# A change to a kernel

A Trainium2 kernel in raw Bass. Each change is traced through the code before it is run; then its result is given, and at the end why.

## The inputs

From the reference program:

~~~python
kernel_name = 'mk_conv_preact_d1_conv_nchw384_r2_1af4f1'
_drawn_inputs = setup_inputs
def setup_inputs(seed: int=0):
    np.random.seed(seed)
    _w = jnp.asarray
    def _rec_inputs():
        import jax
        import jax.numpy as jnp
        _gk = jax.random.key(seed)
        x = -0.0003483 + 1 * jax.random.normal(jax.random.fold_in(_gk, 1), (16, 192, 48, 48), jnp.float32)
        return x
    x = _rec_inputs()
    def _L0_conv_setup():
        import jax, jax.numpy as jnp
        import numpy as np
        EPS = 1e-12
        key = jax.random.key(seed)
        k1, k2, k3 = jax.random.split(key, 3)
        b, c, H, W = (16, 192, 48, 48)
        heads = 8
        x = jax.random.normal(k1, (b, c, H, W), dtype=jnp.float32)
        w_qkv = jax.random.normal(k2, (c, 3 * c), dtype=jnp.float32) / np.sqrt(c)
        temperature = jnp.ones((1, heads, 1, 1), dtype=jnp.float32)
        w_out = jax.random.normal(k3, (c, c), dtype=jnp.float32) / np.sqrt(c)
        b_out = jnp.zeros((c,), dtype=jnp.float32)
        return {'x': x, 'w_qkv': w_qkv, 'temperature': temperature, 'w_out': w_out, 'b_out': b_out}
    _L0_conv_all = _L0_conv_setup()
    _L0_conv_in = {k: v for k, v in _L0_conv_all.items() if k in ('w_qkv', 'temperature', 'w_out', 'b_out')}
    del _L0_conv_all
    return {'x': x, 'L0_conv_w_qkv': _L0_conv_in['w_qkv'], 'L0_conv_temperature': _L0_conv_in['temperature'], 'L0_conv_w_out': _L0_conv_in['w_out'], 'L0_conv_b_out': _L0_conv_in['b_out']}
def setup_inputs(seed=0):
    import zlib
    import numpy as np
    out = dict(_drawn_inputs(seed))
    spreads = {'L0_conv_temperature': (1.0, 0.2), 'L0_conv_b_out': (0.0, 0.1)}
    factors = {}
    for name, (base, spread) in spreads.items():
        noise = np.random.default_rng([zlib.crc32(name.encode()), seed]).standard_normal(out[name].shape)
        drawn = base * np.exp(spread * noise) if base else spread * noise
        out[name] = jnp.asarray(drawn.astype(out[name].dtype))
    for name, factor in factors.items():
        out[name] = (out[name] * factor).astype(out[name].dtype)
    return out
~~~

## The kernel

This version passes the check below. Parts that the changes do not touch are left out, as marked.

~~~python
from contextlib import ExitStack
import numpy as np
import concourse.bass as bass
from concourse import mybir
ALU = mybir.AluOpType
ACT = mybir.ActivationFunctionType
F32 = mybir.dt.float32
F16 = mybir.dt.float16
BF16 = mybir.dt.bfloat16
AX_X = mybir.AxisListType.X
P = 128
HEADS = 8
# ... lines 13 to 17 left out
RING = 4
LOAD_LAG = 2
AHEAD = 3
XN_RING = 3
GN_COL = 400
X_SCALE = 1 / 8
M_SCALE = 8.0
W_SCALE = 16.0
A_SCALE = 16.0
NORM_FACTOR = W_SCALE * X_SCALE ** 2
LOGIT_FACTOR = NORM_FACTOR / (W_SCALE ** 2 * X_SCALE ** 2)
# ... lines 29 to 47 stand in the diff
POOL_SECONDS = (3, 5)
# ... lines 49 to 58 stand in the diff
    B, C, H, W = x.shape
    N = H * W
    D = C // HEADS
    C1 = C - P
    PAIRS = B // 2
    SLOTS = N // P
    HC = C // 2
    NH = HEADS // 2
    GROUPS = 3
# ... lines 68 to 74 stand in the diff
    NB = N // BW
    MINIS = [(t, s) for s in range(NB) for t in (0, 2, 1)]
    FIRST = [(t, g) for t in (1, 0, 2) for g in range(GROUPS)]
    WHOLE = 12
    HIGH_BY_VECTOR = (8, 11)
    BY_POOL = [k for k, (t, s) in enumerate(MINIS) if t == 0 or (t == 2 and s in POOL_SECONDS)]
    BY_VECTOR = [k for k in range(len(MINIS)) if k not in BY_POOL]
    assert (SLOTS + NO) % RING == 0 and NO % RING == SLOTS % RING
    assert C == 192 and GW % P == 0 and SLOTS % 6 == 0 and PAIRS % 2 == 0
    x_d = x.rearrange("b c h w -> b c (h w)")
    o_d = out.rearrange("b c h w -> b c (h w)")
    with ExitStack() as ctx:
        def sb(name, shape, dt=F32):
            return ctx.enter_context(nc.sbuf_tensor(name, shape, dt))
        def sem(name):
            return ctx.enter_context(nc.semaphore(name))
        x_sb = sb("x_sb", [P, NX * TILE])
        h_sb = sb("h_sb", [P, 2, 3, N], F16)
        l_sb = sb("l_sb", [P, 2, 3, N], F16)
        hl = sb("hl", [P, 2, N], F16)
        xn = sb("xn", [P, XN_RING, GW])
        tok = sb("tok", [P, TOK_RING, 2, 384], F16)
        w0 = sb("w0", [P, 3 * C])
        w1 = sb("w1", [P, 3 * C])
        wh0 = sb("wh0", [P, 2 * C], F16)
        wl0 = sb("wl0", [P, 2 * C], F16)
        wh1 = sb("wh1", [P, 2 * C], F16)
        wl1 = sb("wl1", [P, 2 * C], F16)
# ... lines 103 to 112 left out
        wo = sb("wo", [HC, 2, C])
# ... lines 114 to 129 left out
        q16 = sb("q16", [P, 2, 2, 256], F16)
# ... lines 131 to 143 left out
        mh0 = sb("mh0", [P, 2, C], F16)
        ml0 = sb("ml0", [P, 2, C], F16)
        mh1 = sb("mh1", [P, 2, C], F16)
        ml1 = sb("ml1", [P, 3, P], F16)
        g_ps = ctx.enter_context(nc.psum_tensor("g_ps", [P, 2, 512], F32))
        s_ps = ctx.enter_context(nc.psum_tensor("s_ps", [P, 2, 512], F32))
        u_ps = ctx.enter_context(nc.psum_tensor("u_ps", [P, RING, 512], F32))
        z_ps = s_ps[:, 1, 0:C].bitcast(F16)
        def slot_ps(j):
            return u_ps[:, j % RING, 0:384].bitcast(F16)
        def slot_words(j):
            return u_ps[:, j % RING, 0:384]
        def block_ps(n):
            return u_ps[:, (SLOTS + n) % RING, 0:BW]
        qk_ps = s_ps[0:HC, :, 0:2 * C].rearrange("p b (j s c) -> p b j s c", j=2, s=2)
        kk_ps = g_ps[0:HC, 0, 0:2 * C].rearrange("p (b j c) -> p b j c", b=2, j=2)
        lz = s_ps[0:HC, 0, 4 * HC:5 * HC].rearrange("p (a d) -> p a d", a=4)
        ez = s_ps[0:HC, 1, 4 * HC:5 * HC].rearrange("p (a d) -> p a d", a=4)
        am = s_ps[0:HC, 1, 0:4 * HC].rearrange("p (a g d) -> p a g d", a=4, g=NH)
        def sums_ps(first):
            return s_ps[:, 1, GN_COL:GN_COL + 18] if first else u_ps[:, (SLOTS + SUMS_AT + 3) % RING, GN_COL:GN_COL + 18]
        c_group = sem("c_group")
        c_small = sem("c_small")
        c_in = sem("c_in")
# ... lines 168 to 174 stand in the diff
        stat = sem("stat")
        gn_mm = sem("gn_mm")
        gstep = sem("gstep")
        norm = sem("norm")
        h_ok = sem("h_ok")
        xn_ok = sem("xn_ok")
        h0_ok = sem("h0_ok")
        xn0_pool = sem("xn0_pool")
        l0_pool = sem("l0_pool")
# ... lines 184 to 201 left out
        t_mm = sem("t_mm")
        th_ok = sem("th_ok")
# ... lines 204 to 216 left out
        vh_ok = sem("vh_ok")
        vl_ok = sem("vl_ok")
        m_mm = sem("m_mm")
        mh_ok = sem("mh_ok")
        ml_ok = sem("ml_ok")
        out_mm = sem("out_mm")
        out_ok = sem("out_ok")
        STAT, GVAR, NORM, DIAG, SOFT, ATTN = 6, 4, 2, 3, 5, 6
        def high_count(k):
# ... lines 226 to 231 stand in the diff
        class Chain:
            def __init__(self, eng, s, base, length):
                self.eng, self.s, self.base, self.length, self.n = eng, s, base, length, 0
            def then(self, ins):
                ins.then_inc(self.s, 1)
                self.n += 1
                assert self.n <= self.length
                if self.n < self.length:
                    self.eng.wait_ge(self.s, self.base + self.n)
        def xcol(q, t, c, n):
            return x_sb[:, bass.ds((q % NX) * TILE + t * N + c, n)]
        def for_pairs(eng, step):
            for p in range(-1, PAIRS):
                step(p)
        def hooks(p, first, usual, last, last_step):
            at_end = isinstance(p, int) and p == last_step
            return first if isinstance(p, int) and p < 0 else last if at_end else usual
        block = ctx.enter_context(nc.Block())
        @block.sync
        def _(sp):
            def fixed(v):
                return v if isinstance(v, int) else sp.snap(v)
            def places(q):
                return [[fixed((q % NX) * TILE + t * N + g * GW) for t in range(3)] for g in range(GROUPS)]
            def images(q):
                return [fixed(2 * q + b) for b in (0, 1)]
            def ends(at, image, dram, t, c, n):
                rows = [(slice(0, P), slice(0, P), t // 2)] if t != 1 else \
                    [(slice(C1 * b, C1 * b + C1), slice(P, C), b) for b in (0, 1)]
                return [(x_sb[part, bass.ds(at[t], n)],
                         dram[bass.ds(image[b], 1), chan, c:c + n].rearrange("o c n -> (o c) n")) for part, chan, b in rows]
            def load(at, image, par, t, g):
                for chip, dram in ends(at[g], image, x_d, t, g * GW, GW):
                    sp.dma_start(chip, dram).then_inc(x_in[t][g][par], 16)
            def load_lower(g):
                chip, dram = ends(places(0)[g], images(0), x_d, 1, g * GW, GW)[0]
                sp.dma_start(chip, dram).then_inc(x_in[1][g][0], 16)
            def copy_parts(par, g):
                cols = slice(g * GW, g * GW + GW)
                for b in (0, 1):
                    for i, part in enumerate((h_sb, l_sb)):
                        sp.dma_start(hl[C1 * i:C1 * i + C1, b, cols], part[C1 * b:C1 * b + C1, par, 1, cols]
                                     ).then_inc(hl_in[g], 16)
            def step(p, par, more):
# ... lines 276 to 294 stand in the diff
                    sp.dma_start(grp[:, :, :].rearrange("p a m -> p (a m)"), groups.bitcast(BF16)).then_inc(c_group, 16)
                    sp.dma_start(id16[:, :], ident16).then_inc(c_group, 16)
                    sp.dma_start(id32[:, :], ident).then_inc(c_group, 16)
                if q == 1:
                    sp.dma_start(w0[:, :], w_qkv[0:P, :]).then_inc(c_in, 16)
                    sp.dma_start(w1[0:C1, :], w_qkv[P:C, :]).then_inc(c_in, 16)
                    sp.dma_start(w1[C1:P, :], w_qkv[P:C, :]).then_inc(c_in, 16)
                    sp.dma_start(wo[:, :, :], w_out.rearrange("(j p) c -> p j c", j=2)).then_inc(c_in, 16)
                if q == 2:
                    sp.dma_start(mask[:, :], headmask).then_inc(c_small, 16)
                    with nc.allow_non_contiguous_dma(reason="biases and temperatures, once"):
                        sp.dma_start(bias[:, 0:1], b_out[0:P].rearrange("(p o) -> p o", o=1)).then_inc(c_small, 16)
                        sp.dma_start(bias[0:C1, 1:2], b_out[P:C].rearrange("(p o) -> p o", o=1)).then_inc(c_small, 16)
                        sp.dma_start(bias[C1:P, 1:2], b_out[P:C].rearrange("(p o) -> p o", o=1)).then_inc(c_small, 16)
                        t_d = temperature.rearrange("a (j g) b c -> (a b c g) j", j=2)
                        for g in range(NH):
                            sp.dma_start(tmp2[g * D:g * D + D, :], t_d[g:g + 1, :].to_broadcast([D, 2])).then_inc(c_small, 16)
                    sp.wait_ge(bn_done, 3)
                for t, g in FIRST if q == 0 else CHUNKS:
                    if q == 0 and t == 1:
                        load_lower(g)
                    else:
                        load(places(q), images(q), q % 2, t, g)
            for g in range(GROUPS):
                sp.wait_ge(l0_vec, sum(k < 6 * g + 6 for k in BY_VECTOR))
# ... lines 320 to 327 stand in the diff
                pool.wait_ge(norm, NORM)
                for n, k in enumerate(BY_POOL):
                    t, part = MINIS[k]
                    cols, at = slice(part * BW, part * BW + BW), xn[:, n % XN_RING, 0:BW]
                    nc.gpsimd.tensor_scalar(at, xcol(0, t, part * BW, BW), rb[:, 0, 0, t:t + 1], rb[:, 0, 1, t:t + 1],
                                            ALU.mult, ALU.add).then_inc(xn0_pool, 1)
                    pool.wait_ge(xn0_pool, n + 1)
                    pool.wait_ge(h0_ok, high_count(k))
                    nc.gpsimd.tensor_tensor(l_sb[:, 0, t, cols], at, h_sb[:, 0, t, cols], ALU.subtract).then_inc(l0_pool, 1)
            def lows(terms, base, length):
                ch = Chain(pool, low_ok, base, length)
                for dst, src, hi, at in terms:
                    ch.then(nc.gpsimd.tensor_scalar(at, src, W_SCALE, None, ALU.mult))
                    ch.then(nc.gpsimd.tensor_tensor(dst, at, hi, ALU.subtract))
            def low_constants():
                pool.wait_ge(high_ok, 1)
                qk, upper, lower = slice(0, 2 * C), slice(0, C1), slice(C1, P)
                lows(((wl0[:, :], w0[:, qk], wh0[:, :], xn[:, 0, 0:2 * C]),
                      (wl1[upper, :], w1[upper, qk], wh1[upper, :], xn[upper, 1, 0:2 * C]),
                      (wml[upper, 0, :], w1[upper, qk], wmh[upper, 0, :], xn[upper, 2, 0:2 * C]),
                      (wml[lower, 1, :], w1[lower, qk], wmh[lower, 1, :], xn[lower, 0, 0:2 * C])), 0, 8)
# ... lines 349 to 354 left out
            def split(q, par, cs):
                for c in cs:
                    t, g = CHUNKS[c]
                    cols = slice(g * GW, g * GW + GW)
                    pool.wait_ge(h_ok, (q - 1) * NC_ + c + 1)
                    pool.wait_ge(xn_ok, (q - 1) * NC_ + c + 1)
                    nc.gpsimd.tensor_tensor(l_sb[:, par, t, cols], xn[:, c % XN_RING, :], h_sb[:, par, t, cols],
                                            ALU.subtract).then_inc(l_ok, 1)
            def group_power(q, par):
# ... lines 364 to 367 left out
                need(pool, h_ok, (q - 2) * NC_)
                ch = Chain(pool, norm, q * NORM, NORM)
                ch.then(nc.gpsimd.tensor_scalar(rb[:, par, 0, :], grs[:, :], X_SCALE, None, ALU.mult))
                ch.then(nc.gpsimd.tensor_tensor(rb[:, par, 1, :], nmean[:, :], rb[:, par, 0, :], ALU.mult))
# ... lines 372 to 378 left out
            def step(p, par=None, half=None):
                first = isinstance(p, int) and p < 0
                par = p % 2 if isinstance(p, int) else par
# ... lines 382 to 385 left out
                more, norm_next = (not isinstance(p, int) or p + k < PAIRS for k in (1, 2))
# ... lines 387 to 398 left out
        def _(act):
            for g in range(GROUPS):
                act.dma_start(x_sb[C1:P, N + g * GW:N + g * GW + GW],
                              x_d[1:2, P:C, g * GW:g * GW + GW].rearrange("o c n -> (o c) n")).then_inc(x_in[1][g][0], 16)
            def chunk_value(q, par, c):
# ... lines 404 to 409 left out
                nc.scalar.activation(xn[:, c % XN_RING, :], xcol(q, t, g * GW, GW), ACT.Identity,
                                     bias=rb[:, par, 1, t:t + 1], scale=rb[:, par, 0, t:t + 1]).then_inc(xn_ok, 1)
            def chunk_high(q, par, c):
                t, g = CHUNKS[c]
                nc.scalar.activation(h_sb[:, par, t, g * GW:g * GW + GW], xcol(q, t, g * GW, GW), ACT.Identity,
                                     bias=rb[:, par, 1, t:t + 1], scale=rb[:, par, 0, t:t + 1]).then_inc(h_ok, 1)
# ... lines 416 to 420 left out
            def high_constants():
# ... lines 422 to 426 left out
                for b in (0, 1):
                    r = slice(C1 * b, C1 * b + C1)
                    nc.scalar.mul(wmh[r, b, :], w1[r, qk], W_SCALE)
                nc.scalar.mul(woh[:, :, 0:C], wo[:, :, :], W_SCALE)
                nc.scalar.mul(woh[:, :, C:C + P], wo[:, :, 0:P], W_SCALE).then_inc(high_ok, 1)
            def split(q, par, what):
                t, g = CHUNKS[int(str(what)[-1])]
                if str(what)[0] != "x" and t == 0:
                    need(act, out_mm, (q - 2) * NO + (g + 1) * NO // GROUPS)
                if not isinstance(what, str) or what[0] == "x":
                    chunk_value(q, par, int(str(what)[-1]))
                if not isinstance(what, str) or what[0] == "h":
                    chunk_high(q, par, int(str(what)[-1]))
            def to_tok(q, j):
                act.wait_ge(tr_mm, q * SLOTS + j + 1)
                need(act, gram_mm, q * SLOTS + j + 1 - TOK_RING)
                nc.scalar.copy(tok[:, j % TOK_RING, :, :].rearrange("p b n -> p (b n)").bitcast(F32), slot_words(j)
                               ).then_inc(tok_a, 1)
            def exp(q):
                act.wait_ge(soft, (q + 1) * SOFT)
                nc.scalar.activation(ez[:, :, :], lz[:, :, :], ACT.Exp).then_inc(exp_ok, 1)
            def high_v(q):
                for b in (0, 1):
                    act.wait_ge(v_mm, 2 * q + b + 1)
                    nc.scalar.copy(vh[:, b, :], s_ps[0:HC, b, 0:2 * C]).then_inc(vh_ok, 1)
            def high_m(q):
                act.wait_ge(m_mm, 2 * q + 1)
                nc.scalar.mul(mh0[:, :, :].rearrange("p b c -> p (b c)"), s_ps[:, 0, 0:2 * C], M_EVAC).then_inc(mh_ok, 1)
                act.wait_ge(m_mm, 2 * q + 2)
                for b in (0, 1):
                    r = slice(C1 * b, C1 * b + C1)
                    ins = nc.scalar.mul(mh1[r, b, :], s_ps[r, 1, 0:C], M_EVAC)
                ins.then_inc(mh_ok, 1)
                act.wait_ge(mh_ok, 3 * q + 2)
                for b in (0, 1):
                    ins = nc.scalar.copy(mh1[C1 * (1 - b):C1 * (1 - b) + C1, b, :], mh1[C1 * b:C1 * b + C1, b, :])
                ins.then_inc(mh_ok, 1)
            def small_gram(q):
                act.wait_ge(gram_mm, (q + 1) * SLOTS)
                for b in (0, 1):
                    nc.scalar.copy(e16[:, b, :], g_ps[:, b, G_C:512]).then_inc(e_ok, 1)
            def high_gram(q):
                for b in (0, 1):
                    act.wait_ge(gfull, 2 * q + b + 1)
# ... lines 471 to 477 stand in the diff
            def of_chunk(what):
                return isinstance(what, int) or what[0] in "xh"
            def step(p, par=None, half=None):
                first = isinstance(p, int) and p < 0
                loop = not isinstance(p, int)
                par = p % 2 if not loop else par
                gram, small, norm_next = loop or p + 1 < PAIRS, not first, loop or p + 2 < PAIRS
                if first:
                    high_constants()
# ... lines 487 to 489 left out
                for j in range(SLOTS):
                    if gram:
                        to_tok(p + 1, j)
                    for what in hooks(p, FIRST_ACT_A, ACT_A, LAST_ACT_A, PAIRS - 1).get(j, ()):
                        if first:
                            first_high(what)
                        elif of_chunk(what):
                            if gram:
                                split(p + 1, 1 - par, what)
                        elif small:
                            small_steps[what](p)
                if gram:
                    small_gram(p + 1)
                    high_gram(p + 1)
                for what in hooks(p, FIRST_ACT_B, ACT_B, LAST_ACT_B, PAIRS - 2):
                    if of_chunk(what):
                        if norm_next:
                            split(p + 2, par, what)
                    elif gram:
# ... lines 509 to 511 left out
        def _(dve):
            V = nc.vector
            V.memset(minus_half[:, :], -0.5).then_inc(out_ok, NO)
            V.memset(wl1[C1:P, :], 0.0)
            for z in (wmh, wml):
                V.memset(z[C1:P, 0, :], 0.0)
                V.memset(z[0:C1, 1, :], 0.0)
            V.memset(ml1[:, :, :], 0.0).then_inc(fills, 1)
            qk = slice(0, 2 * C)
# ... lines 521 to 540 left out
            def first_low(i):
# ... lines 542 to 544 left out
                if BY_VECTOR[i] in HIGH_BY_VECTOR:
                    V.tensor_copy(h_sb[:, 0, t, cols], s_ps[:, i % 2, 0:BW]).then_inc(h0_vec, 1)
# ... lines 547 to 572 left out
            def group_variance(q, first):
# ... lines 574 to 581 left out
                dve.wait_ge(gstep, (q + 1) * GVAR)
                V.tensor_scalar(nmean[:, :], gsum[:, :, 0], -1.0, None, ALU.mult)
                V.tensor_scalar(gvar[:, :], gvar[:, :], GN_EPS, GN_EPS, ALU.add, ALU.max).then_inc(var_ok, 1)
            def norms(q):
# ... lines 586 to 592 left out
            def spread(q):
# ... lines 594 to 597 left out
            def softmax_in(q):
# ... lines 599 to 601 left out
                ch.then(V.tensor_tensor(lg[:, :, :], s_ps[0:HC, 0, 0:4 * HC].rearrange("p (a c) -> p a c", a=4),
# ... lines 603 to 621 left out
            def low_v(q):
                for b in (0, 1):
                    dve.wait_ge(vh_ok, 2 * q + b + 1)
                    V.tensor_tensor(vl[:, b, :], s_ps[0:HC, b, 0:2 * C], vh[:, b, :], ALU.subtract).then_inc(vl_ok, 1)
            def lowm(dst, src, hi):
                return V.scalar_tensor_tensor(out=dst, in0=src, scalar=M_EVAC, in1=hi, op0=ALU.mult, op1=ALU.subtract)
            def low_m0(q):
                dve.wait_ge(mh_ok, 3 * q + 1)
                lowm(ml0[:, :, :].rearrange("p b c -> p (b c)"), s_ps[:, 0, 0:2 * C],
                     mh0[:, :, :].rearrange("p b c -> p (b c)")).then_inc(ml_ok, 1)
            def low_m1(q):
                dve.wait_ge(mh_ok, 3 * q + 2)
                l1 = ml1[:, :, :].rearrange("p t c -> p (t c)")
                lowm(l1[0:C1, 0:C], s_ps[0:C1, 1, 0:C], mh1[0:C1, 0, :])
                lowm(l1[C1:P, C:2 * C], s_ps[C1:P, 1, 0:C], mh1[C1:P, 1, :]).then_inc(ml_ok, 1)
            def low_gram(q):
                for b in (0, 1):
                    dve.wait_ge(gh_ok, 2 * q + b + 1)
                    V.tensor_tensor(q16[:, b, 1, :], g_ps[:, b, 0:256], q16[:, b, 0, :], ALU.subtract
                                    ).then_inc(gl_ok, 1)
            def z_copy(q):
                dve.wait_ge(z_mm, q + 1)
# ... lines 644 to 650 stand in the diff
                dve.wait_ge(out_mm, q * NO + n + 1)
                xs = xcol(q, t, c, w)
                V.scalar_tensor_tensor(out=xs, in0=block_ps(n), scalar=bias[:, t:t + 1], in1=xs,
                                       op0=ALU.add, op1=ALU.add).then_inc(out_ok, 1)
            small_steps = {"gram": low_gram, "z": z_copy, "t0": lambda q: low_t(q, 0), "t1": lambda q: low_t(q, 1),
                           "t2": lambda q: low_t(q, 2), "norms": norms, "spread": spread, "soft_in": softmax_in,
                           "soft_out": softmax_out, "v": low_v, "m0": low_m0, "m1": low_m1}
            def step(p):
                first, gram, small, norm_next = p < 0, p + 1 < PAIRS, p >= 0, p + 2 < PAIRS
                now = [(p + 2, k) for k in range(0 if first else BN_EARLY, 3 * NB)] if norm_next else []
                later = [(p + 3, k) for k in range(BN_EARLY)] if p + 3 < PAIRS else []
                def pieces(todo, count):
                    for _ in range(count if todo else 0):
                        piece(*todo.pop(0))
                def norm_step(what):
                    if what == "var":
# ... lines 667 to 669 left out
                if first:
                    order = [CHUNKS.index(chunk) * 2 + i for chunk in FIRST for i in (0, 1)]
                    for n, k in enumerate(order):
# ... lines 673 to 684 left out
                for j in range(SLOTS):
                    for what in hooks(p, FIRST_VEC_A, VEC_A, LAST_VEC_A, PAIRS - 1).get(j, ()):
                        if what == "stats":
                            if norm_next:
                                norm_step(what)
                        elif what == "bn":
                            pieces(now, 1)
                        elif what == "wv":
# ... lines 693 to 713 left out
        def _(pe):
            def mm(dst, lhs, rhs, start, stop=False):
                return nc.tensor.matmul(dst, lhs, rhs, start=start, stop=stop, skip_group_check=True)
            def transpose_wv():
                pe.wait_ge(c_in, 64)
                pe.wait_ge(l0_vec, len(BY_VECTOR))
                for j in (0, 1):
                    cols = slice(2 * C + HC * j, 2 * C + HC * j + HC)
                    nc.tensor.transpose(s_ps[0:HC, 0, C * j:C * j + P], w0[:, cols], id32[:, :])
                    last = nc.tensor.transpose(s_ps[0:HC, 0, C * j + P:C * j + C], w1[0:C1, cols], id32[0:C1, 0:C1])
                last.then_inc(wv_tr, 1)
            def group_sums(q, first):
                pe.wait_ge(stat, (q + 1) * STAT)
                if not first:
                    pe.wait_ge(out_ok, (q - 1) * NO + SUMS_AT)
                dst_ps = sums_ps(first)
                for dst, srcs in ((0, ((0, 0), (1, 4))), (1, ((1, 1), (0, 2), (2, 3))), (2, ((2, 0), (1, 5)))):
                    for k, (src, g) in enumerate(srcs):
                        last = mm(dst_ps[:, 6 * dst:6 * dst + 6], grp[:, g, :],
                                  parts[:, :, src, :], k == 0, k == len(srcs) - 1)
                last.then_inc(gn_mm, 1)
            def in_tok(q, j):
                pe.wait_ge(tok_a, q * SLOTS + j + 1)
            def transposes(q, par, j):
# ... lines 738 to 746 left out
                elif q > 0 and j * P % GW == 0:
                    pe.wait_ge(h_ok, (q - 1) * NC_ + 3 * (j * P // GW) + 3)
                    pe.wait_ge(l_ok, (q - 1) * NC_ + 3 * (j * P // GW) + 3)
                bank = slot_ps(j).rearrange("p (b n) -> p b n", b=2)
                px = slice(P * j, P * j + P)
                for b in (0, 1):
                    nc.tensor.transpose(bank[:, b, 0:P], h_sb[:, par, 2 * b, px], id16[:, :])
                    nc.tensor.transpose(bank[:, b, 256:384], l_sb[:, par, 2 * b, px], id16[:, :])
                nc.tensor.transpose(bank[:, :, P:P + C1], h_sb[:, par, 1, px], id16[:, :])
                nc.tensor.transpose(bank[:, :, P + C1:P + 2 * C1], l_sb[:, par, 1, px], id16[:, :]).then_inc(tr_mm, 1)
            def gram(q, j):
                in_tok(q, j)
                if j == 0:
                    need(pe, tl_ok, 3 * q)
                    need(pe, diag, (q - 1) * DIAG + 1)
                first, end = j == 0, j == SLOTS - 1
                for b in (0, 1):
                    s = tok[:, j % TOK_RING, b, :]
                    bank = g_ps[:, b, :]
                    mm(bank.rearrange("p (r c) -> p r c", r=2)[:, :, 0:C], s[:, 0:P], s[:, 0:384], first)
                    mm(bank[:, G_C:G_C + C1], s[:, P:256], s[:, P:C], False)
                    last = mm(bank[:, G_B:G_B + C1], s[:, 256:384], s[:, P:C], False)
                last.then_inc(gram_mm, 1)
            def finish_gram(q):
                def wide(bank, e, end):
                    mm(bank[:, 0:P], e[:, 128:256], id16[:, :], False)
                    mm(bank[:, 0:P], id16[:, :], e[:, 128:256], False)
                    mm(bank[:, P:C], id16[:, :], e[:, 64:128], False)
                    return mm(bank[:, P:C], id16[:, :], e[:, 256:320], False, end)
                def corner(bank, e, end):
                    mm(bank[0:C1, G_C:G_C + C1], e[C1:P, 0:C1], id16[C1:P, C1:P], False)
                    return mm(bank[0:C1, G_C:G_C + C1], id16[C1:P, C1:P], e[C1:P, 0:C1], False, end)
                for b, parts_ in ((0, (wide, corner)), (1, (corner, wide))):
                    pe.wait_ge(e_ok, 2 * q + b + 1)
                    parts_[0](g_ps[:, b, :], e16[:, b, :], False)
                    parts_[1](g_ps[:, b, :], e16[:, b, :], True).then_inc(gfull, 1)
            def gram_weights(q, ready):
                z = z16
                if q == 0:
                    if not ready:
                        pe.wait_ge(wv_ok, 2)
                        pe.wait_ge(high_ok, 1)
                    pe.wait_ge(low_ok, 4 if ready else 2)
                if not ready:
# ... lines 791 to 817 stand in the diff
                for b, i, rows in corners:
                    nc.tensor.transpose(z_ps[rows, C * b:C * b + P], q16[:, b, i, P:C], id16[:, :])
                for b, i, rows in corners:
                    last = nc.tensor.transpose(z_ps[rows, C * b + P:C * b + C], q16[0:C1, b, i, C:256], id16[0:C1, 0:C1])
                last.then_inc(z_mm, 1)
            def scores(q):
                pe.wait_ge(tl_ok, 3 * q + 3)
                if q == 0:
                    pe.wait_ge(low_ok, 8)
                for b in (0, 1):
                    for j in (0, 1):
                        qc = slice(HC * j, HC * j + HC)
                        kc = slice(C + HC * j, C + HC * j + HC)
                        for dst, lc, rc in ((qk_ps[:, b, j, :, :], qc, None), (kk_ps[:, b, j, :], kc, kc)):
                            def cols(w):
                                return w[:, rc] if rc else w.rearrange("p (s c) -> p s c", s=2)[:, :, qc]
                            terms = [(tq[:, b, 0, lc], wh0[:, :]), (tq[:, b, 1, lc], wh0[:, :]), (tq[:, b, 0, lc], wl0[:, :]),
                                     (tq[:, 2, 0, lc], wmh[:, b, :]), (tq[:, 2, 1, lc], wmh[:, b, :]),
                                     (tq[:, 2, 0, lc], wml[:, b, :])]
                            for k, (lhs, w) in enumerate(terms):
                                last = mm(dst, lhs, cols(w), k == 0, k == 5)
                last.then_inc(s_mm, 1)
            def flip(q):
                pe.wait_ge(qk_ok, q + 1)
                for a in range(4):
                    last = nc.tensor.transpose(s_ps[0:HC, 0, HC * a:HC * a + HC], qk_s[:, a, :], id32[0:HC, 0:HC])
                last.then_inc(flip_mm, 1)
            def attn_values(q):
                pe.wait_ge(attn, (q + 1) * ATTN)
                for b in (0, 1):
                    for j in (0, 1):
                        a_hi, a_lo = (ax[:, i, 2 * b + j, :, :].rearrange("p g d -> p (g d)") for i in (0, 1))
                        dst = s_ps[0:HC, b, C * j:C * j + C]
                        mm(dst, a_hi, wvh[:, j, :], True)
                        mm(dst, a_hi, wvl[:, j, :], False)
                        last = mm(dst, a_lo, wvh[:, j, :], False, True)
                    last.then_inc(v_mm, 1)
            def folded_weights(q):
# ... lines 856 to 858 left out
                for b in (0, 1):
                    for j in (0, 1):
                        c0 = C * j
                        dst = s_ps[:, 0, C * b:C * b + C]
                        mm(dst, vh[:, b, c0:c0 + P], woh[:, j, 0:C], j == 0)
                        mm(dst, vh[:, b, c0:c0 + P], wol[:, j, 0:C], False)
                        last = mm(dst, vl[:, b, c0:c0 + P], woh[:, j, 0:C], False, j == 1)
                last.then_inc(m_mm, 1)
                for j in (0, 1):
                    for k in range(3):
                        for b in (0, 1):
                            v, wo = ((vh, woh), (vh, wol), (vl, woh))[k]
# ... lines 871 to 911 stand in the diff
            def step(p, par=None, half=None):
                first = isinstance(p, int) and p < 0
                loop = not isinstance(p, int)
                par = p % 2 if not loop else par
                if first:
                    pe.wait_ge(c_group, 48)
                    group_sums(0, True)
                more, small, norm_next = loop or p + 1 < PAIRS, not first, loop or p + 2 < PAIRS
                if more:
                    for j in range(AHEAD):
                        transposes(p + 1, 1 - par, j)
                for j in range(SLOTS):
                    if more:
                        gram(p + 1, j)
                        if j + AHEAD < SLOTS:
                            transposes(p + 1, 1 - par, j + AHEAD)
                    for what in hooks(p, FIRST_PE_A, PE_A, LAST_PE_A, PAIRS - 1).get(j, ()):
                        if what == "sums":
                            if norm_next:
                                group_sums(p + 2, first)
                        elif what == "wv":
                            transpose_wv()
                        elif small:
# ... lines 935 to 949 stand in the diff
    channel = [np.arange(P), P + np.arange(P) % C1, np.arange(P)]
    image = [np.zeros(P, int), np.arange(P) // C1, np.ones(P, int)]
    grp = np.zeros((P, 6, P), np.float32)
    for n, (src, dst) in enumerate(((0, 0), (1, 1), (0, 1), (2, 1), (1, 0), (1, 2))):
        grp[:, n, :] = ((channel[src] // CG)[:, None] == (channel[dst] // CG)[None]) & \
            (image[src][:, None] == image[dst][None])
    head = np.arange(C // 2) // (C // HEADS)
    return {"ident": np.eye(P, dtype=np.float32), "ident16": np.eye(P, dtype=np.float16),
            "groups": (grp.reshape(P, 6 * P).view(np.uint32) >> 16).astype(np.uint16),
# ... lines 959 to 961 left out
def kernel(**inputs):
# ... lines 963 to 973 left out
    for i, (shape, dtype) in enumerate(_OUTS):
# ... lines 975 to 980 left out
~~~

## The check

Each version is built for the chip and then run in the instruction-level simulator with its race detector on. The run must end, and the outputs must be finite and agree with the reference within bounds. A version can fail by a data race, a semaphore race, a deadlock, NaN or inf, wrong values, a read of memory that it has not written, or a refusal by the build. The simulator fills memory that was never written with NaN and refuses most reads of bytes that still belong to an earlier tile.

## Change 1, to the kernel above

~~~diff
--- before.py
+++ after.py
@@ -29,19 +29,19 @@
 M_EVAC = M_SCALE / (W_SCALE ** 2 * A_SCALE)
 G_C, G_HL, G_B = 192, 256, 448
 PE_A = {0: ["flip"], 8: ["v"], 11: ["m"]}
-PE_B = {0: ["gram"], 2: ["sums"], 4: ["w0"], 6: ["w1"], 12: ["scores"]}
+PE_B = {0: ["gram"], 2: ["sums"], "in 4": ["w0"], "in 7": ["w1"], 12: ["scores"]}
 ACT_A = {0: ["h6"], 2: ["h7"], 4: ["x8"], 6: ["exp", "h8"], 11: ["v"], 14: ["m"]}
-ACT_B = ["x0", "t0", "t1", "t2", "h0", 1, 2, 3, 4, 5, "x6", "x7"]
+ACT_B = ["x0", "t2", "t0", "t1", "h0", 1, 2, 3, 4, 5, "x6", "x7"]
 POOL_B = ["power", 0, 1, 2, 3, 4, "norms", 5, 6, 7, 8]
 VEC_A = {0: ["soft_in"], 3: ["soft_out"], 7: ["v"], 11: ["m0"], 13: ["m1"], 17: ["stats"]}
-VEC_B = {0: ["gram"], 2: ["var"], 4: ["z"], 6: ["t0", "t1", "t2"], 12: ["norms"], 17: ["spread", "bn", "bn", "bn", "bn"]}
+VEC_B = {0: ["gram"], 2: ["var"], 3: ["z"], 5: ["t2"], 7: ["t0", "t1"], 12: ["norms"], 17: ["spread", "bn", "bn", "bn", "bn"]}
 FIRST_PE_A = {14: ["wv"]}
 FIRST_PE_B = {0: ["gram", "sums"], 2: ["w0"], 7: ["w1", "scores"]}
 FIRST_ACT_A = {1: [6, 7], 2: [9], 3: [10], 4: [12], 5: [13], 6: [14]}
-FIRST_ACT_B = [0, "x1", "t0", "t1", "t2", "h1", 2, 3, 4, 5, "x6", "x7"]
+FIRST_ACT_B = [0, "x1", "t2", "t0", "t1", "h1", 2, 3, 4, 5, "x6", "x7"]
 FIRST_POOL_B = ["power", 0, 1, 2, 3, 4, "norms", 5, 6, 7, 8]
 FIRST_VEC_A = {17: ["bn"] * 7 + ["stats", "wv"]}
-FIRST_VEC_B = {0: ["gram", "var", "z", "t0", "t1"], 1: ["t2", "bn", "bn", "wo", "norms", "spread", "bn", "bn"]}
+FIRST_VEC_B = {0: ["gram", "var", "z", "t2", "t0"], 1: ["t1", "bn", "bn", "wo", "norms", "spread", "bn", "bn"]}
 FIRST_BN = (0, 2, 2, 2, 1)
 BN_A = {1: 2, 5: 4, 9: 6, 11: 2}
 BN_EARLY = 4
@@ -49,10 +49,10 @@
 LAST_PE_A = {0: ["m"]}
 LAST_PE_B = {0: ["gram"], 2: ["w0"], 3: ["w1"], 5: ["scores"], 10: ["flip"], 16: ["v"]}
 LAST_ACT_A = {0: ["m"]}
-LAST_ACT_B = ["t0", "t1", "t2", "exp", "v"]
+LAST_ACT_B = ["t2", "t0", "t1", "exp", "v"]
 LAST_POOL_B = ["norms"]
 LAST_VEC_A = {0: ["m0", "m1"]}
-LAST_VEC_B = {0: ["gram"], 2: ["z"], 3: ["t0", "t1", "t2"], 5: ["norms"], 8: ["spread"], 10: ["soft_in"], 12: ["soft_out"],
+LAST_VEC_B = {0: ["gram"], 2: ["z"], 3: ["t2", "t0", "t1"], 5: ["norms"], 8: ["spread"], 10: ["soft_in"], 12: ["soft_out"],
               15: ["v"]}
 SUMS_AT = next(n for n, what in PE_B.items() if "sums" in what)
 def preact_attention(nc, x, w_qkv, temperature, w_out, b_out, ident, ident16, groups, headmask, out):
@@ -68,7 +68,8 @@
     GW = N // GROUPS
     BW = GW // 2
     TILE = 3 * N
-    OUTS = [(t, g * GW + k * BW) for g in range(GROUPS) for t in (0, 2, 1) for k in (0, 1)]
+    ROWS = [(t, g) for g in range(GROUPS) for t in ((1, 0, 2) if g == 1 else (0, 2, 1))]
+    OUTS = [(t, g * GW + k * BW) for t, g in ROWS for k in (0, 1)]
     NO = len(OUTS)
     CHUNKS = [(t, g) for g in range(GROUPS) for t in (0, 2, 1)]
     NC_ = len(CHUNKS)
@@ -168,7 +169,7 @@
         fills = sem("fills")
         wv_tr = sem("wv_tr")
         x_in = [[[sem(f"x_in{t}_{g}_{m}") for m in (0, 1)] for g in range(GROUPS)] for t in range(3)]
-        stored = [sem(f"stored{t}") for t in range(3)]
+        stored = [[sem(f"stored{t}_{g}") for g in range(GROUPS)] for t in range(3)]
         hl_in = [sem(f"hl_in{g}") for g in range(GROUPS)]
         bn_done = sem("bn_done")
         aggr = sem("aggr")
@@ -226,6 +227,7 @@
             if k < WHOLE:
                 return k + 1 - sum(n <= k for n in HIGH_BY_VECTOR)
             return WHOLE - len(HIGH_BY_VECTOR) + (k - WHOLE) % 3 + 1
+        T_AT = (2, 3, 1)
         def need(eng, s, value):
             if not isinstance(value, int) or value > 0:
                 eng.wait_ge(s, value)
@@ -276,19 +278,19 @@
                 at, image, done = places(p), images(p), [fixed((p + 1) * NO + 2 * k + 2) for k in range(NC_)]
                 image_in = images(p + NX)
                 halves = [fixed(p * NC_ + 3 * g + 3) for g in range(GROUPS)]
-                landed = [fixed((p * GROUPS + g + 1) * (32 if t == 1 else 16)) for t, g in CHUNKS]
+                landed = [fixed((p + 1) * (32 if t == 1 else 16)) for t, g in ROWS]
                 for k in range(NC_ + LOAD_LAG):
                     if k < NC_:
-                        t, g = CHUNKS[k]
+                        t, g = ROWS[k]
                         sp.wait_ge(out_ok, done[k])
                         for chip, dram in ends(at[g], image, o_d, t, g * GW, GW):
-                            sp.dma_start(dram, chip).then_inc(stored[t], 16)
-                        if t == 1 and not (isinstance(p, int) and p + 1 == PAIRS):
+                            sp.dma_start(dram, chip).then_inc(stored[t][g], 16)
+                        if k % 3 == 2 and not (isinstance(p, int) and p + 1 == PAIRS):
                             sp.wait_ge(l_ok, halves[g])
                             copy_parts(1 - par, g)
                     if more and k >= LOAD_LAG:
-                        t, g = CHUNKS[k - LOAD_LAG]
-                        sp.wait_ge(stored[t], landed[k - LOAD_LAG])
+                        t, g = ROWS[k - LOAD_LAG]
+                        sp.wait_ge(stored[t][g], landed[k - LOAD_LAG])
                         load(at, image_in, 1 - par, t, g)
             for q in range(NX):
                 if q == 1:
@@ -320,8 +322,8 @@
                 copy_parts(0, g)
             for p in range(PAIRS):
                 step(p, p % 2, p + NX < PAIRS)
-            for t in range(3):
-                sp.wait_ge(stored[t], PAIRS * GROUPS * (32 if t == 1 else 16))
+            for t, g in ROWS:
+                sp.wait_ge(stored[t][g], PAIRS * (32 if t == 1 else 16))
         @block.gpsimd
         def _(pool):
             def first_split():
@@ -471,7 +473,7 @@
                     nc.scalar.copy(q16[:, b, 0, :], g_ps[:, b, 0:256]).then_inc(gh_ok, 1)
             def high_t(q, k):
                 src = g_ps[:, k, :] if k < 2 else s_ps[:, 0, :]
-                act.wait_ge(t_mm, 3 * q + k + 1)
+                act.wait_ge(t_mm, 3 * q + T_AT[k])
                 nc.scalar.copy(tq[:, k, 0, :], src[:, 0:2 * C]).then_inc(th_ok, 1)
             small_steps = {"t0": lambda q: high_t(q, 0), "t1": lambda q: high_t(q, 1), "t2": lambda q: high_t(q, 2),
                            "exp": exp, "v": high_v, "m": high_m}
@@ -644,7 +646,7 @@
                 V.tensor_copy(z16[:, :, :].rearrange("p b c -> p (b c)"), z_ps).then_inc(z_ok, 1)
             def low_t(q, k):
                 src = g_ps[:, k, :] if k < 2 else s_ps[:, 0, :]
-                dve.wait_ge(th_ok, 3 * q + k + 1)
+                dve.wait_ge(th_ok, 3 * q + T_AT[k])
                 V.tensor_tensor(tq[:, k, 1, :], src[:, 0:2 * C], tq[:, k, 0, :], ALU.subtract).then_inc(tl_ok, 1)
             def result(q, n):
                 (t, c), w = OUTS[n], BW
@@ -791,27 +793,34 @@
                     pe.wait_ge(gl_ok, 2 * q + 2)
                 else:
                     pe.wait_ge(z_ok, q + 1)
-                for b in (0, 1):
-                    dst = g_ps[:, b, 0:2 * C]
-                    hi, lo = (q16[:, b, i, 0:P] for i in (0, 1))
+                def whole_rows():
+                    for b in (0, 1):
+                        dst = g_ps[:, b, 0:2 * C]
+                        hi, lo = (q16[:, b, i, 0:P] for i in (0, 1))
+                        if not ready:
+                            mm(dst, hi, wh0[:, :], True)
+                            mm(dst, hi, wl0[:, :], False)
+                            mm(dst, lo, wh0[:, :], False)
+                        else:
+                            mm(dst, z[:, b, 0:P], wh1[:, :], False)
+                            mm(dst, z[:, b, 0:P], wl1[:, :], False, True).then_inc(t_mm, 1)
+                def shared_rows():
                     if not ready:
-                        mm(dst, hi, wh0[:, :], True)
-                        mm(dst, hi, wl0[:, :], False)
-                        mm(dst, lo, wh0[:, :], False)
-                    else:
-                        mm(dst, z[:, b, 0:P], wh1[:, :], False)
-                        mm(dst, z[:, b, 0:P], wl1[:, :], False, True).then_inc(t_mm, 1)
-                if not ready:
-                    need(pe, ml_ok, 2 * q)
-                for k in (range(3, 5) if ready else range(3)):
-                    for b in (0, 1):
-                        dst = s_ps[C1 * b:C1 * b + C1, 0, 0:2 * C]
-                        hi, lo = (q16[:, b, i, P:C] for i in (0, 1))
-                        lhs, rhs = ((hi, wh0), (hi, wl0), (lo, wh0), (z[:, b, P:C], wh1), (z[:, b, P:C], wl1))[k]
-                        last = mm(dst, lhs, rhs[:, :], k == 0, k == 4)
+                        need(pe, ml_ok, 2 * q)
+                    for k in (range(3, 5) if ready else range(3)):
+                        for b in (0, 1):
+                            dst = s_ps[C1 * b:C1 * b + C1, 0, 0:2 * C]
+                            hi, lo = (q16[:, b, i, P:C] for i in (0, 1))
+                            lhs, rhs = ((hi, wh0), (hi, wl0), (lo, wh0), (z[:, b, P:C], wh1), (z[:, b, P:C], wl1))[k]
+                            last = mm(dst, lhs, rhs[:, :], k == 0, k == 4)
+                    if ready:
+                        last.then_inc(t_mm, 1)
                 if ready:
-                    last.then_inc(t_mm, 1)
+                    shared_rows()
+                    whole_rows()
                     return
+                whole_rows()
+                shared_rows()
                 if q == 0:
                     pe.wait_ge(gstep, GVAR + 1)
                 corners = [(b, i, slice(C1 * i, C1 * i + C1)) for b in (0, 1) for i in (0, 1)]
@@ -871,41 +880,60 @@
                             last = mm(s_ps[C1 * b:C1 * b + C1, 1, 0:C], v[:, b, C * j + P:C * j + C],
                                       wo[:, j, P * b:P * b + C], j == 0 and k == 0, j == 1 and k == 2)
                 last.then_inc(m_mm, 1)
-            def result(q, par, n, sums):
+            def result(q, par, n, sums, between):
                 (t, c), w = OUTS[n], BW
+                h, l = (a[:, par, :, :] for a in (h_sb, l_sb))
+                def bank_free(n):
+                    if n >= RING:
+                        pe.wait_ge(out_ok, (q + 1) * NO + n - RING + 1)
+                    elif isinstance(q, int) and q == PAIRS - 1:
+                        pe.wait_ge(out_ok, q * NO + NO - RING + (n + SLOTS) % RING + 1)
+                def lower_weights(n, start):
+                    at = OUTS[n][1]
+                    return mm(block_ps(n), ml1[:, 1, :], h[:, 1, at:at + w], start, not start)
+                def two_halves(start):
+                    dst = block_ps(n)
+                    for b in (0, 1):
+                        mm(dst[C1 * b:C1 * b + C1, :], mh1[:, b, P - P * b:C - P * b], hl[:, b, c:c + w], start)
+                    for k, (m, a) in enumerate(((mh0, h), (mh0, l), (ml0, h))):
+                        for b in (0, 1):
+                            last = mm(dst[C1 * b:C1 * b + C1, :], m[:, b, P:C], a[:, 2 * b, c:c + w], False,
+                                      k == 2 and not start)
+                    return last
                 if n == 0:
                     pe.wait_ge(ml_ok, 2 * q + 2)
                     pe.wait_ge(mh_ok, 3 * q + 3)
-                if n >= RING:
-                    pe.wait_ge(out_ok, (q + 1) * NO + n - RING + 1)
-                elif isinstance(q, int) and q == PAIRS - 1:
-                    pe.wait_ge(out_ok, q * NO + NO - RING + (n + SLOTS) % RING + 1)
-                if sums:
-                    pe.wait_ge(gstep, (q + 2) * GVAR + 1)
+                if n not in (5, 17):
+                    bank_free(n)
                 if n % (NO // GROUPS) == 0:
                     pe.wait_ge(hl_in[n // (NO // GROUPS)], (q + 1) * 64)
-                dst = block_ps(n)
-                h, l = (a[:, par, :, c:c + w] for a in (h_sb, l_sb))
                 if t != 1:
-                    b = t // 2
-                    mm(dst, mh0[:, b, 0:P], h[:, t, :], True)
-                    mm(dst, mh0[:, b, 0:P], l[:, t, :], False)
-                    mm(dst, mh1[:, b, C1 * b:C1 * b + P], hl[:, b, c:c + w], False)
-                    mm(dst, ml0[:, b, 0:P], h[:, t, :], False)
-                    mm(dst, ml1[:, t, :], h[:, 1, :], False, True).then_inc(out_mm, 1)
+                    b, dst, x = t // 2, block_ps(n), slice(c, c + w)
+                    mm(dst, mh0[:, b, 0:P], h[:, t, x], True)
+                    mm(dst, mh0[:, b, 0:P], l[:, t, x], False)
+                    mm(dst, mh1[:, b, C1 * b:C1 * b + P], hl[:, b, x], False)
+                    mm(dst, ml0[:, b, 0:P], h[:, t, x], False)
+                    mm(dst, ml1[:, t, :], h[:, 1, x], False, True).then_inc(out_mm, 1)
+                elif n in (4, 16):
+                    lower_weights(n, True)
+                    bank_free(n + 1)
+                    if sums:
+                        pe.wait_ge(gstep, (q + 2) * GVAR + 1)
+                    if n == 4:
+                        lower_weights(n + 1, True)
+                    between()
+                    two_halves(False).then_inc(out_mm, 1)
+                elif n == 5:
+                    two_halves(False).then_inc(out_mm, 1)
+                elif n == 17:
+                    two_halves(True)
+                    lower_weights(n, False).then_inc(out_mm, 1)
                 else:
-                    whole_first = n % 2 == 0
-                    if whole_first:
-                        mm(dst, ml1[:, 1, :], h[:, 1, :], True)
-                    for b in (0, 1):
-                        mm(dst[C1 * b:C1 * b + C1, :], mh1[:, b, P - P * b:C - P * b], hl[:, b, c:c + w], not whole_first)
-                    for k, (m, a) in enumerate(((mh0, h), (mh0, l), (ml0, h))):
-                        for b in (0, 1):
-                            last = mm(dst[C1 * b:C1 * b + C1, :], m[:, b, P:C], a[:, 2 * b, :], False,
-                                      whole_first and k == 2)
-                    if not whole_first:
-                        last = mm(dst, ml1[:, 1, :], h[:, 1, :], False, True)
-                    last.then_inc(out_mm, 1)
+                    two_halves(True)
+                    if n == 7:
+                        between()
+                        for k in (6, 7):
+                            lower_weights(k, False).then_inc(out_mm, 1)
             small_steps = {"gram": finish_gram, "w0": lambda q: gram_weights(q, False),
                            "w1": lambda q: gram_weights(q, True), "scores": scores, "flip": flip,
                            "v": attn_values, "m": folded_weights}
@@ -935,15 +963,18 @@
                             small_steps[what](p)
                 if first:
                     pe.wait_ge(fills, 1)
-                for n in range(NO):
-                    if small:
-                        result(p, par, n, norm_next and n == SUMS_AT + 3)
-                    for what in hooks(p, FIRST_PE_B, PE_B, LAST_PE_B, PAIRS - 2).get(n, ()):
+                table = hooks(p, FIRST_PE_B, PE_B, LAST_PE_B, PAIRS - 2)
+                def steps_at(place):
+                    for what in table.get(place, ()):
                         if what == "sums":
                             if norm_next:
                                 group_sums(p + 2, first)
                         elif more:
                             small_steps[what](p + 1)
+                for n in range(NO):
+                    if small:
+                        result(p, par, n, norm_next and n == SUMS_AT + 2, lambda: steps_at(f"in {n}"))
+                    steps_at(n)
             for_pairs(pe, step)
 def constants():
     C, C1 = 192, 64
~~~

### Trace

1. Hunks in order.
 - Tables: `w0`/`w1` move to keys `"in 4"` and `"in 7"`. The `t` steps become t2, t0, t1 on ACT and DVE. DVE `z` moves to 3, t2 to 5, t0/t1 to 7.
 - `ROWS`/`OUTS`: group 1 puts t=1 first.
 - `stored` becomes 3x3 semaphores.
 - `T_AT = (2, 3, 1)` is new.
 - SP step: stores, `landed` and reloads follow `ROWS`; `copy_parts` is keyed on `k % 3 == 2`; the final waits change.
 - `high_t`/`low_t`: thresholds on `t_mm`, `th_ok`.
 - `gram_weights`: split into `whole_rows`/`shared_rows`, with the shared rows first when ready (g_ps, s_ps bank 0).
 - `result`: t=1 blocks share `ml1[:, 1]` over two ring banks, with `between`.
 - PE step: `steps_at`, and `sums` passed at `SUMS_AT + 2`.

2. Numbers. N = 2304, GW = 768, BW = 384, NO = 18, SLOTS = 18, RING = 4, PAIRS = 8. `SUMS_AT` scans the dict in order; key 2 holds "sums", so it is 2. The string keys do no arithmetic.
 `OUTS`: n=4,5 are (1,g0); 6,7 are (1,g1); 8,9 are (0,g1); 10,11 are (2,g1); 16,17 are (1,g2). Ring bank is (18+n)%4: n=4→2, 5→3, 6→0, 7→1, 16→2, 17→3.
 The t=1 cases 4, 5, 6, 7, 16, 17 each have a branch, and every other n takes `t != 1`.

3. Does each t=1 block get all its products and a correct first flag?
 - n=4: `lower_weights(4, True)` starts 128 partitions, then `two_halves(False)` adds eight matmuls.
 - n=5: `lower_weights(n + 1, True)` is issued in trip 4, and `two_halves(False)` in trip 5.
 - n=6: `two_halves(True)` in trip 6. Trip 7 does the same for 7, then `for k in (6, 7)` adds the lower weights with `at = OUTS[n][1]`, so each uses its own columns.
 - n=16 starts with lower weights; n=17 runs `two_halves(True)`, then `lower_weights(n, False)`.
 In `two_halves(True)` each half starts at partitions 0-63 or 64-127. The PSUM page of the Trainium skill says the first-matmul clear covers the bank times the written 32-partition quadrants, so the halves do not clear each other. The later 128-partition matmul finds bits set everywhere and adds. No sum is lost.

4. Can another start hit an open bank? Blocks 4 and 5 are open in banks 2 and 3 while `w0` runs; `w0` writes g_ps, s_ps bank 0 and z_ps (s_ps bank 1). Blocks 6 and 7 are open in banks 0 and 1 while `w1` writes s_ps bank 0 and g_ps. `group_sums` uses u_ps bank (18+5)%4 = 3, columns 400-417, but is issued at place 2, before block 5 opens. Separate banks, and for the sums the issue order, close this.

5. Does block 5 wait for the sums to be read? Its start writes bank 3, from which DVE reads the sums. In trip 4, `bank_free(n + 1)` waits `out_ok >= (q+1)*18+2`, so block 1 has been evacuated. Then `if sums: pe.wait_ge(gstep, (q + 2) * GVAR + 1)` runs, with `sums` true at n == 4, before `lower_weights(n + 1, True)`. The wait moved together with the first write of bank 3. Trip 5 skips `bank_free`, but trip 4 performed it. Likewise trip 16 performs 17's: `out_ok >= (q+1)*18+14`.
 For pair 7, n<4 takes the other arm with unchanged numbers; 4 and 5 take the first arm.

6. Do out_mm counts match DVE's `out_mm >= q*NO+n+1`? Trips 0-5 give one each, trip 6 gives none, trip 7 gives two with 6 before 7, and the rest one each: 18 total. The TensorE page states that matmuls complete in program order, so count 7 means block 6.

7. Deadlock in a middle step, p=2: PE trip 4 needs out_ok for blocks 0 and 1 plus a gstep from pair 4's variance, which DVE runs at place 2. DVE `z` at 3 waits `z_mm` from `w0`, issued in PE trip 4 after those waits. `w0` waits `gl_ok`, done by DVE at place 0. No cycle.
 DVE t2 at 5 waits th_ok, then ACT waits t_mm, from `w1` inside PE trip 7. PE reaches that after `bank_free(6)` (three blocks) and `bank_free(7)` (four). Whether DVE hooks run just before or after the block of the same number, four results are done by then. `w1` also needs `z_ok`, given at place 3. DVE blocks 6 and 7 need the lower weights that follow `w1`, which waits on nothing from DVE beyond z.
 DVE t0, t1 at 7 need t_mm 2 and 3, both from `w1`. `scores` at 12 waits tl_ok 3q+3; `bank_free(12)` needs nine results, and block 8 follows t1. Closed.

8. First and last steps. At p=-1 `small` is false and `result` is not called; `FIRST_PE_B` has integer keys, so no `w0` is lost. At p=6 `LAST_PE_B` has integer keys 2, 3, 5, and the `in` lookups find nothing. DVE z at 2 and t steps at 3 follow `w0` at 2 and `w1` at 3, while PE trip 5 still reaches `scores`. At p=7 the table is `PE_B`, but `elif more` is false and sums need `norm_next`. The lambda over `n` is called within its own trip.

9. t ordering. `w1` gives t_mm 1 on the shared rows (k=2), 2 on g_ps bank 0 (k=0), 3 on bank 1 (k=1). `T_AT = (2, 3, 1)` indexed by k gives exactly that. All three ACT tables run t2, t0, t1, so th_ok counts the same way; DVE follows the same order in every table, t1 falling at place 1 in the first. ACT reading s_ps bank 0 overlaps PE writing g_ps, and ACT reading g_ps bank 0 overlaps PE writing bank 1, so no collision. `scores` overwrites both only after all three tl_ok. In `w1` the sums resume with k=3,4 without a start, and the bits of `w0` remain: nothing between issues a start in s_ps bank 0 or g_ps.

10. Is overwriting h_sb, l_sb or hl still guarded? ACT waits `out_mm >= (q-2)*NO + (g+1)*6` at the t=0 chunk of each group. Group 1 is still n=6..11, and every read of its columns in `result`, lower weights included, belongs to those blocks. Pool waits h_ok before l_sb. For hl, SP's `copy_parts` at k=2, 5, 8 follows `out_ok >= (p+1)*18+2k+2`, meaning six, twelve or eighteen blocks. PE waits `hl_in[1]` at n=6, before `two_halves(True)`. Testing t == 1 would have copied at k=3, too early; the diff's `k % 3 == 2` avoids that.

11. Stores and reloads. `done[k]` matches `ROWS[k]`, whose blocks are n=2k, 2k+1. One visit adds 16, or 32 for t=1, to `stored[t][g]`; the reload waits `(p+1)*` that. The next pair's store on that semaphore is issued by the same SP queue after the wait, so later increments cannot meet it. In the last three pairs several stores may be in flight, but the only wait left is the full total, 128 or 256. Reload indexes 3-5 precede the k=8 `l_ok` wait, as group 1 did. Six semaphores are added; the total cannot be formed.

12. The riskiest access is block 5's early start in bank 3, which the sums share. It is closed by `pe.wait_ge(gstep, (q + 2) * GVAR + 1)` placed before it. The left-out DVE loop and the left-out transpose waits remain unseen; bank numbers and evacuation order are unchanged for them. No fault was found, so the forecast is a pass.

Verdict before the run: it passes the check (chance of passing: 91 in 100).

### Result

The version passed the check. It also gave the right result on a Trainium2 chip.

## Why change 1 passed

A near version failed with a semaphore race:

~~~text
SemaphoreRace: SP (I-138) waits for semaphore $124 stored1 >= 32, which can be met by SP (I-121) (incremented it to 16), SP (I-122) (incremented it to 32) and also by SP (I-131) (incremented it to 48), SP (I-132) (incremented it to 64): on hardware the wait may pass after either.
~~~

From that version to this one:

~~~diff
--- before.py
+++ after.py
@@ -170,5 +170,5 @@
         wv_tr = sem("wv_tr")
         x_in = [[[sem(f"x_in{t}_{g}_{m}") for m in (0, 1)] for g in range(GROUPS)] for t in range(3)]
-        stored = [sem(f"stored{t}") for t in range(3)]
+        stored = [[sem(f"stored{t}_{g}") for g in range(GROUPS)] for t in range(3)]
         hl_in = [sem(f"hl_in{g}") for g in range(GROUPS)]
         bn_done = sem("bn_done")
@@ -279,5 +279,5 @@
                 image_in = images(p + NX)
                 halves = [fixed(p * NC_ + 3 * g + 3) for g in range(GROUPS)]
-                landed = [fixed((p * GROUPS + g + 1) * (32 if t == 1 else 16)) for t, g in ROWS]
+                landed = [fixed((p + 1) * (32 if t == 1 else 16)) for t, g in ROWS]
                 for k in range(NC_ + LOAD_LAG):
                     if k < NC_:
@@ -285,5 +285,5 @@
                         sp.wait_ge(out_ok, done[k])
                         for chip, dram in ends(at[g], image, o_d, t, g * GW, GW):
-                            sp.dma_start(dram, chip).then_inc(stored[t], 16)
+                            sp.dma_start(dram, chip).then_inc(stored[t][g], 16)
                         if k % 3 == 2 and not (isinstance(p, int) and p + 1 == PAIRS):
                             sp.wait_ge(l_ok, halves[g])
@@ -291,5 +291,5 @@
                     if more and k >= LOAD_LAG:
                         t, g = ROWS[k - LOAD_LAG]
-                        sp.wait_ge(stored[t], landed[k - LOAD_LAG])
+                        sp.wait_ge(stored[t][g], landed[k - LOAD_LAG])
                         load(at, image_in, 1 - par, t, g)
             for q in range(NX):
@@ -323,6 +323,6 @@
             for p in range(PAIRS):
                 step(p, p % 2, p + NX < PAIRS)
-            for t in range(3):
-                sp.wait_ge(stored[t], PAIRS * GROUPS * (32 if t == 1 else 16))
+            for t, g in ROWS:
+                sp.wait_ge(stored[t][g], PAIRS * (32 if t == 1 else 16))
         @block.gpsimd
         def _(pool):
~~~

The easiest break is the store-to-reload wait on SP. `ROWS` puts (1,0) at k=2 and (1,1) at k=3. With `LOAD_LAG = 2`, the reload wait for (1,0) comes in trip 4, after the (1,1) stores were issued.

With one semaphore per t, the first pair's wait at 32 could be met by increments of either store. The message names this: `stored1 >= 32`, with I-121/I-122 and I-131/I-132 (likely the two halves of (1,0) and (1,1)). The reload's wait then does not show that the (1,0) stores are complete. In that version t=0 (k=4, 6) and t=2 (k=5, 7) likewise issue the later store in the waiting trip, ahead of the wait. The old order spaced each t by 3, so each wait came first.

The passing version uses `stored[t][g]`, incremented by one (t, g) visit per pair and awaited at `(p + 1) * (32 if t == 1 else 16)`. While reloads run, that wait precedes the semaphore's next store; afterwards only the full total is awaited.

The rule is in the message and in the Trainium skill's DMA page: two in-flight DMAs sharing a semaphore can fill each other's count. The near version on a chip: not run.

The trace in hindsight. Step 11 decided it: "issued by the same SP queue after the wait, so later increments cannot meet it" is exactly what the near version lacked. Its numbers recount: 9 − 3 = 6 added semaphores, and totals 8·16 = 128 and 8·32 = 256.

Step 12 ranked block 5's early start in bank 3 as riskiest; its `gstep` guard is real, but the near run points to the store semaphores. Step 11's "last three pairs" rests on the left-out value of `NX`; the final full-total waits do not depend on it. Step 7 leaned on the left-out DVE loop, and the pass in the simulator and on the chip settles that no deadlock arises there.

To carry over. When a change reorders DMA stores that share a semaphore, compare the spacing of stores on each semaphore with the lag of its wait: a later store issued before the wait can meet its count unless it is ordered after the stores that the wait counts, or each in-flight store has its own semaphore.
